# A change to a kernel

A Trainium2 kernel in raw Bass. Each change is traced through the code before it is run; then its result is given, and at the end why.

## The inputs

The reference program's inputs, by name, type and shape:

~~~text
L0_attn_x: float32 [1, 4096, 256]
L0_attn_W_kqv: float32 [256, 768]
L0_ffn_gate_weight: float32 [64, 256]
L0_ffn_e_bias: float32 [64]
L0_ffn_w1: float32 [64, 128, 256]
L0_ffn_w2: float32 [64, 256, 128]
L0_ffn_w3: float32 [64, 128, 256]
L0_ffn_shared_gate: float32 [256, 256]
L0_ffn_shared_up: float32 [256, 256]
L0_ffn_shared_down: float32 [256, 256]
L0_c: float32 [1, 256]
L0_wmod: float32 [256, 1536]
L1_attn_w_q: float32 [16, 16, 16]
L1_attn_w_k: float32 [16, 16, 16]
L1_attn_w_v: float32 [16, 16, 16]
L1_ffn_Wq: float32 [256, 512]
L1_ffn_Wk: float32 [256, 512]
L1_ffn_Wv: float32 [256, 512]
L1_ffn_Wqa: float32 [256, 64]
L1_ffn_Wqb: float32 [64, 512]
L1_ffn_Wka: float32 [256, 64]
L1_ffn_Wkb: float32 [64, 512]
L1_ffn_Wg1a: float32 [256, 16]
L1_ffn_Wg1b: float32 [16, 512]
L1_ffn_bg1: float32 [512]
L1_ffn_Wg2a: float32 [256, 16]
L1_ffn_Wg2b: float32 [16, 512]
L1_ffn_bg2: float32 [512]
L1_ffn_We: float32 [256, 4]
L1_ffn_Wga: float32 [256, 64]
L1_ffn_Wgb: float32 [64, 512]
L1_ffn_norm_w: float32 [64]
L1_ffn_Wo: float32 [512, 256]
L1_c: float32 [1, 256]
L1_wmod: float32 [256, 1536]
~~~

## The kernel

This version passes the check below. Parts that the changes do not touch are left out, as marked.

~~~python
from contextlib import ExitStack, contextmanager
import concourse.bass as bass
from concourse import mybir
P = 128
T = 4096
D = 256
KD = D // P
NT = T // P
CH = 512
NC = T // CH
TC = CH // P
LN_EPS = 1e-5
# ... lines 13 to 20 left out
SA, CA, GA, SB, CB, GB = range(6)
E = 64
# ... lines 23 to 25 left out
TOPK = 8
# ... lines 27 to 34 left out
def fresh_semaphores(nc, prefix):
    taken = []
    def sem(name):
        taken.append(nc.alloc_semaphore(prefix + name))
        return taken[-1]
    yield sem
    nc.clear_and_free_semaphores(taken)
    nc.all_engine_barrier()
def hold(eng, semaphore, value, passed):
    eng.wait_ge(semaphore, value)
    eng.sem_inc(passed, 1)
def modulation(nc, mod, ident, identb, c_in, w_in):
    with ExitStack() as ctx:
        sb = lambda n, s, d=F32: ctx.enter_context(nc.sbuf_tensor("mod_" + n, s, d))
        sem = ctx.enter_context(fresh_semaphores(nc, "mod_"))
# ... lines 50 to 59 left out
        ps = [[ctx.enter_context(nc.psum_tensor(f"ps_mod{l}{n}", [P, CH], F32)) for n in range(3)] for l in range(2)]
        c_loaded, w_loaded, c_exped, ones_set, id_clear, wide_ready, mod_summed, dve_step, ident_set = (
            sem(n) for n in ("c_loaded", "w_loaded", "c_exped", "ones_set", "id_clear", "wide_ready", "mod_summed",
                             "dve_step", "ident_set"))
        with nc.Block() as block:
# ... lines 65 to 79 left out
            def _(act):
                act.wait_ge(c_loaded, 32)
                act.activation(c_exp[:, :, :], c_col[:, :, :], ACT.Exp, scale=-1.0).then_inc(c_exped, 1)
            @block.vector
            def _(dve):
                n = [0]
                def link(ins):
                    n[0] += 1
                    ins.then_inc(dve_step, 1)
                    dve.wait_ge(dve_step, n[0])
# ... lines 90 to 133 left out
AUX = BIAS + 2 * NPR
LAID = AUX + NPART * HD0
KROWS = AUX + 3 * HD0
def norm_chunk(dve, step, passed, base, x, stats, aggr, rstd, h, scale, shift, order=lambda ap: ap, out=None):
    for j in range(TC):
        last = dve.bn_stats(stats[:, j, :], x[:, j, :])
# ... lines 140 to 142 left out
        last = dve.bn_aggr(aggr[:, j, :], stats[:, j, :])
    last.then_inc(step, 1)
    dve.wait_ge(step, base + 2)
    dve.tensor_scalar_add(rstd[:, :], aggr[:, :, 1], LN_EPS).then_inc(step, 1)
    dve.wait_ge(step, base + 4)
    dve.reciprocal(rstd[:, :], rstd[:, :]).then_inc(step, 1)
    dve.wait_ge(step, base + 5)
    for j in range(TC):
        last = dve.tensor_scalar(h[:, j, :], x[:, j, :], aggr[:, j, 0:1], rstd[:, j:j + 1], ALU.subtract, ALU.mult)
# ... lines 152 to 154 left out
    dve.tensor_tensor(h[:, :, :], h[:, :, :], wide(scale), ALU.mult).then_inc(step, 1)
    dve.wait_ge(step, base + 7)
    dve.tensor_tensor(h[:, :, :] if out is None else out, order(h[:, :, :]), order(wide(shift)),
                      ALU.add).then_inc(step, 1)
    dve.wait_ge(step, base + 8)
NORM_STEPS = 8
def sqrt_chunk(act, step, base, rstd):
    act.wait_ge(step, base + 3)
    act.activation(rstd[:, :], rstd[:, :], ACT.Sqrt).then_inc(step, 1)
# ... lines 164 to 171 left out
def project_heads(nc, xres, mod, ident, x_in, w_in, q_laid, k_laid, v_aug, k_aux, q_aux):
    with ExitStack() as ctx:
        sb = lambda n, s, d=F32: ctx.enter_context(nc.sbuf_tensor("proj_" + n, s, d))
        pb = lambda n, s, d=F32: ctx.enter_context(nc.psum_tensor("proj_" + n, s, d))
        sem = ctx.enter_context(fresh_semaphores(nc, "proj_"))
# ... lines 177 to 179 left out
        stats, aggr, rstd = sb("stats", [P, TC, 6]), sb("aggr", [P, TC, 2]), sb("rstd", [P, TC])
# ... lines 181 to 185 left out
        w_loaded, aux_set = sem("w_loaded"), sem("aux_set")
        x_loaded = [sem(f"x_loaded{i}") for i in range(2)]
        norm_step, hT_summed, hT_copied, dve_passed, sp_passed = (
            sem(n) for n in ("norm_step", "hT_summed", "hT_copied", "dve_passed", "sp_passed"))
        qk_summed, qk_high, qk_parts, v_set, v_summed, v_copied = (
            sem(n) for n in ("qk_summed", "qk_high", "qk_parts", "v_set", "v_summed", "v_copied"))
        parts_stored = [sem(f"parts_stored{b}") for b in range(4)]
        v_stored = [sem(f"v_stored{i}") for i in range(2)]
        NB = 4
        cols = [D, D + P, 0, P]
        with nc.Block() as block:
            @block.sync
            def _(sp):
                x_view = x_in.rearrange("a (n p) d -> p (a n) d", p=P)
                sp.dma_start(w[:, :, :], w_in.rearrange("(k p) n -> p k n", p=P)).then_inc(w_loaded, 16)
                with sp.Fori(0, NC // 2) as t:
                    for i in range(2):
                        sp.wait_ge(x_loaded[i], 16 * t)
                        tiles = bass.ds((2 * t + i) * TC, TC)
                        sp.dma_start(xres[:, tiles, :], x_view[:, tiles, :]).then_inc(x_loaded[i], 16)
                for laid, aux in ((k_laid, k_aux), (q_laid, q_aux)):
                    sp.dma_start(laid[:, 0:AUX, :], aux).then_inc(aux_set, 16)
                with sp.Fori(0, NC) as c:
                    for b in range(NB):
                        laid = q_laid if b < 2 else k_laid
                        hold(sp, qk_parts, NB * (c + 1) + b + 1, sp_passed)
                        for i in range(NPART):
                            rows = laid[b % 2 * (H0 // 2):(b % 2 + 1) * (H0 // 2), AUX + i * HD0:AUX + (i + 1) * HD0,
                                        bass.ds(c * CH, CH)]
                            sp.dma_start(rows, parts[b][:, i, :].bitcast(F32)).then_inc(parts_stored[b], 16)
# ... lines 216 to 226 left out
            def _(act):
# ... lines 228 to 232 left out
                def chunk(c, t, i, another):
                    for b in range(NB):
                        act.wait_ge(qk_summed, NB * c + b + 1)
                        act.wait_ge(parts_stored[b], 16 * NPART * c)
                        act.activation(parts[b][:, 0, :], psQ[b][:, :], ACT.Copy,
                                       scale=SCALE0 if b < 2 else 1.0).then_inc(qk_high, 1)
# ... lines 239 to 261 left out
            def _(dve):
                dve.sem_inc(qk_parts, NB)
# ... lines 264 to 268 left out
                def chunk(c, t, i, another):
                    for b in range(NB):
                        dve.wait_ge(qk_high, NB * c + b + 1)
                        dve.scalar_tensor_tensor(out=parts[b][:, 1, :], in0=psQ[b][:, :],
                                                 scalar=SCALE0 if b < 2 else 1.0, in1=parts[b][:, 0, :].bitcast(F32),
                                                 op0=ALU.mult, op1=ALU.subtract).then_inc(qk_parts, 1)
# ... lines 275 to 280 left out
            def _(pe):
                pe.sem_inc(hT_summed, KD)
                pe.sem_inc(v_summed, 2)
# ... lines 284 to 321 left out
class Chain:
    def __init__(self, eng, semaphore, base=0, passed=None, always=False):
        self.eng, self.semaphore, self.base, self.n, self.passed, self.always = eng, semaphore, base, 0, passed, always
    def __call__(self, ins, held=False):
        self.n += 1
        ins.then_inc(self.semaphore, 1)
        self.eng.wait_ge(self.semaphore, self.base + self.n)
        if self.passed is not None and (held or self.always):
            self.eng.sem_inc(self.passed, 1)
class Routing:
    def __init__(self, keep):
        sb = lambda n, s, d=F32: keep("route_" + n, s, d)
        ngt = TC * NGRP
        self.pay, self.tok = sb("pay", [P, TC, PAY]), sb("tok", [P, TC * D])
        self.o = [sb(f"o{g}", [P, CH]) for g in range(NG)]
        self.wr, self.bias = sb("wr", [P, KD, E]), sb("e_bias_wide", [P, E])
        self.rden, self.stats = sb("rden", [P, TC, H0]), sb("stats", [P, TC, 6])
        self.aggr, self.rstd = sb("aggr", [P, TC, 2]), sb("rstd", [P, TC])
        self.scores, self.biased = sb("scores", [P, TC, E]), sb("biased", [P, TC, E])
# ... lines 341 to 346 left out
        self.best, self.mask, self.maskb = sb("best", [P, TC, TOPK]), sb("mask", [P, TC, E]), sb("maskb", [P, TC, E], BF16)
        self.wsum, self.ranks = sb("wsum", [P, TC]), sb("ranks", [P, 2, TC, E])
        self.key8, self.none8 = sb("key8", [P, TC, TOPK]), sb("none8", [P, TC, TOPK])
        self.now = sb("now", [P, TC, TOPK], I32)
        self.taken, self.first_row, self.spare = sb("taken", [P, E]), sb("first_row", [P, E]), sb("spare", [P, 1])
        self.below = sb("below", [P, NGRP, NGRP])
        self.prior, self.onesb = sb("prior", [P, P], BF16), sb("onesb", [P, P], BF16)
        self.power, self.eps = sb("power", [P, TC]), sb("eps", [P, TC])
    def heads(self):
        return self.tok[:, :].rearrange("p (n d) -> p n d", n=TC)
    def turned(self):
        return self.tok[:, :].rearrange("p (k n) -> p k n", k=KD)
def every_tile(row):
    return row.unsqueeze(1).to_broadcast([P, TC, row.shape[-1]])
def divide_heads(dve, link, r, j, ps):
    heads = ps.rearrange("p (h w) -> p h w", h=H0)
    link(dve.reciprocal(r.rden[:, j, :], heads[:, :, HD0]))
    return dve.tensor_tensor(r.heads()[:, j, :].rearrange("p (h d) -> p h d", h=H0), heads[:, :, 0:HD0],
                             r.rden[:, j, :].unsqueeze(2).to_broadcast([P, H0, HD0]), ALU.mult)
def row_statistics(dve, link, r, x):
    for j in range(TC):
        last = dve.bn_stats(r.stats[:, j, :], x(j))
    link(last, held=True)
    for j in range(TC):
        last = dve.bn_aggr(r.aggr[:, j, :], r.stats[:, j, :])
    return last
# ... lines 373 to 383 stand in the diff
    (h0, l0), (h1, m1, l1) = (high[0], low[0]), (high[1], high[2], low[1])
    dve.tensor_tensor(h1[:, :, :], h0[:, :, 0:n], h0[:, :, n:2 * n], ALU.max)
    dve.tensor_tensor(m1[:, :, :], h0[:, :, 0:n], h0[:, :, n:2 * n], ALU.min)
    link(dve.tensor_tensor(l1[:, :, :], l0[:, :, 0:n], l0[:, :, n:2 * n], ALU.max))
    link(dve.tensor_tensor(l1[:, :, :], l1[:, :, :], m1[:, :, :], ALU.max))
def group_extremes(dve, link, r):
    link(dve.tensor_tensor(r.biased[:, :, :], r.scores[:, :, :], every_tile(r.bias[:, :]), ALU.add))
# ... lines 391 to 394 left out
def group_order(dve, link, r):
    pair_extremes(dve, link, r, (r.hi2, r.hi3, r.mid3), (r.lo2, r.lo3), 1)
    link(dve.tensor_tensor(r.gsum[:, :, :].rearrange("p n (g a) -> p (n g) a", a=1), r.hi3[:, :, :], r.lo3[:, :, :],
                           ALU.add))
    other = r.gsum[:, :, :].unsqueeze(2).to_broadcast([P, TC, NGRP, NGRP])
    own = r.gsum[:, :, :].unsqueeze(3).to_broadcast([P, TC, NGRP, NGRP])
    dve.tensor_tensor(r.ahead[:, :, :, :], other, own, ALU.is_gt)
    return dve.tensor_tensor(r.tied[:, :, :, :], other, own, ALU.is_equal)
def open_groups(eng, link, r):
    link(eng.tensor_tensor(r.tied[:, :, :, :], r.tied[:, :, :, :],
                           r.below[:, :, :].unsqueeze(1).to_broadcast([P, TC, NGRP, NGRP]), ALU.mult))
    link(eng.tensor_tensor(r.ahead[:, :, :, :], r.ahead[:, :, :, :], r.tied[:, :, :, :], ALU.add))
    for w in (4, 2):
        link(eng.tensor_tensor(r.ahead[:, :, :, 0:w], r.ahead[:, :, :, 0:w], r.ahead[:, :, :, w:2 * w], ALU.add))
    link(eng.tensor_tensor(r.rank[:, :, :], r.ahead[:, :, :, 0], r.ahead[:, :, :, 1], ALU.add))
    link(eng.tensor_scalar(r.rank[:, :, :], r.rank[:, :, :], float(TOPG), None, ALU.is_lt))
    return eng.tensor_tensor(r.open[:, :, :].rearrange("p n (g e) -> p n g e", g=NGRP),
                             r.biased[:, :, :].rearrange("p n (g e) -> p n g e", g=NGRP),
                             r.rank[:, :, :].unsqueeze(3).to_broadcast([P, TC, NGRP, GE]), ALU.mult)
def best_experts(dve, link, r):
    for n in range(TC):
        last = dve.max(out=r.best[:, n, :], in_=r.open[:, n, :])
    link(last, held=True)
    for n in range(TC):
        last = dve.match_replace(out=r.picked[:, n, :], in_to_replace=r.best[:, n, :], in_values=r.open[:, n, :],
                                 imm_value=TAKEN)
# ... lines 421 to 424 left out
def weight_sums(dve, link, r):
    link(dve.tensor_reduce(r.wsum[:, :], r.pay[:, :, D:D + E], AX, ALU.add))
    link(dve.tensor_scalar_add(r.wsum[:, :], r.wsum[:, :], 1e-20))
    return dve.reciprocal(r.wsum[:, :], r.wsum[:, :])
def weights_and_places(eng, link, r, ahead_here, in_tiles):
    weights = r.pay[:, :, D:D + E]
    base, pos, fits = r.biased, r.picked, r.open
    link(eng.tensor_scalar(r.wsum[:, :], r.wsum[:, :], ROUTE_SCALE, None, ALU.mult))
    eng.tensor_tensor(weights, weights, r.wsum[:, :].unsqueeze(2).to_broadcast([P, TC, E]), ALU.mult)
    link(eng.tensor_tensor(base[:, 1, :], in_tiles[:, 0, :], r.taken[:, :], ALU.add))
    eng.tensor_tensor(pos[:, 0, :], ahead_here[:, 0, :], r.taken[:, :], ALU.add)
    for n in range(2, TC):
        link(eng.tensor_tensor(base[:, n, :], in_tiles[:, n - 1, :], base[:, n - 1, :], ALU.add))
    eng.tensor_tensor(r.taken[:, :], in_tiles[:, TC - 1, :], base[:, TC - 1, :], ALU.add)
    link(eng.tensor_tensor(pos[:, 1:TC, :], ahead_here[:, 1:TC, :], base[:, 1:TC, :], ALU.add))
    link(eng.tensor_scalar(fits[:, :, :], pos[:, :, :], float(CAP), None, ALU.is_lt))
    eng.tensor_tensor(fits[:, :, :], fits[:, :, :], r.mask[:, :, :], ALU.mult)
    link(eng.tensor_tensor(pos[:, :, :], pos[:, :, :], every_tile(r.first_row[:, :]), ALU.add))
    return eng.tensor_tensor(pos[:, :, :], pos[:, :, :], fits[:, :, :], ALU.mult)
def chosen_slots(dve, link, r):
    for n in range(TC):
        last = dve.max(out=r.key8[:, n, :], in_=r.picked[:, n, :])
    link(last)
    link(dve.tensor_scalar(r.none8[:, :, :], r.key8[:, :, :], 0.0, None, ALU.is_equal))
    link(dve.scalar_tensor_tensor(out=r.key8[:, :, :], in0=r.none8[:, :, :], scalar=r.spare[:, 0:1],
                                  in1=r.key8[:, :, :], op0=ALU.mult, op1=ALU.add))
    return dve.tensor_scalar_add(r.now[:, :, :], r.key8[:, :, :], -1.0)
def send_rows(pool, r, x_rows, scattered):
    for n in range(TC):
        for k in range(TOPK):
            pool.indirect_dma_start(out=x_rows, out_offset=bass.IndirectOffsetOnAxis(
                ap=r.now[:, n, k:k + 1].bitcast(U32), axis=0), in_=r.pay[:, n, :], in_offset=None,
                bounds_check=SLOTS - 1, oob_is_err=False).then_inc(scattered, 16)
def routing_constants(pool, r, const_set):
# ... lines 459 to 469 left out
    pool.iota(r.first_row[:, :], pattern=[[CAP, E]], base=1, channel_multiplier=0,
              allow_small_or_imprecise_dtypes=True).then_inc(const_set, 1)
    pool.iota(r.spare[:, :], pattern=[[0, 1]], base=SLOTS + 1, channel_multiplier=1,
              allow_small_or_imprecise_dtypes=True).then_inc(const_set, 1)
ROUTE_CONSTANTS = 10
# ... lines 475 to 482 stand in the diff
def extras_ahead(g, u):
    return sum(1 for xg, xk in EXTRA if xg < g or xg == g and unit_at(xk) < u)
def unit_place(c, g, d, u):
    ahead = g + d - 1
    if isinstance(c, int) and NG * c + ahead < 0:
# ... lines 488 to 490 left out
    if isinstance(block, int) and block == 0:
        return place
    return place + len(EXTRA) * (block - 1) + extras_ahead(row, u)
def extra_place(c, i):
    g, k = EXTRA[i]
# ... lines 496 to 502 stand in the diff
        sb = lambda n, s, d=F32: ctx.enter_context(nc.sbuf_tensor("attn_" + n, s, d))
        pb = lambda n, s, d=F32: ctx.enter_context(nc.psum_tensor("attn_" + n, s, d))
        sem = ctx.enter_context(fresh_semaphores(nc, "attn_"))
        keys = [sb(f"keys{i}", [P, NPR, T], F32R) for i in range(2)]
        quer = [sb(f"quer{g}", [P, NPR, CH], F32R) for g in range(NG)]
# ... lines 508 to 516 left out
        k_loaded = [[sem(f"k_loaded{i}{b}") for b in range(4)] for i in range(2)]
        q_loaded = [sem(f"q_loaded{g}") for g in range(NG)]
        v_loaded = [sem(f"v_loaded{b}") for b in range(4)]
        unit_summed, unit_read, max_ready, high_ready, low_ready, rows_turned, rows_stored, rows_loaded = (
            sem(n) for n in ("unit_summed", "unit_read", "max_ready", "high_ready", "low_ready", "rows_turned",
                             "rows_stored", "rows_loaded"))
# ... lines 523 to 532 stand in the diff
        with nc.Block() as block:
            @block.sync
            def _(sp):
                def load_keys(g, b):
                    i, n = g % 2, slice(b * QUART * P, (b + 1) * QUART * P)
# ... lines 538 to 543 left out
                def load_queries(c, g):
                    n = bass.ds(c * CH, CH)
# ... lines 546 to 555 left out
                def set_rows(s, g):
                    hold(sp, rows_turned, s + 1, sp_passed)
                    sp.dma_start(m_rows.rearrange("(ct b i) -> b ct i", b=4, i=P // 4),
                                 mturned[:, :]).then_inc(rows_stored, 16)
                    hold(sp, rows_stored, 16 * (s + 1), sp_passed)
                    for h in range(2):
                        rows = m_rows.rearrange("(h r q) -> h r q", h=2, q=CH)[h]
                        at = slice(h * HALF + BIAS, h * HALF + AUX)
                        sp.dma_start(quer[g][at, :, :].bitcast(F32),
                                     rows.unsqueeze(1).to_broadcast([AUX - BIAS, NPR, CH])).then_inc(rows_loaded, 16)
                def step(c, g, last):
                    s = NG * c + g
                    for b in range(4):
# ... lines 569 to 573 left out
                        if not (last and g == NG - 1):
                            hold(sp, pv_done, 2 * (NT * s + (b + 1) * QUART + 2), sp_passed)
                            load_vals((g + 1) % NG, b)
                    if not last:
                        hold(sp, score_ready, EXPS * (s + 1), sp_passed)
# ... lines 579 to 597 left out
            def _(pool):
# ... lines 599 to 604 left out
                for b in range(SLOTS // step_rows):
                    pool.wait_ge(unit_read, 2 + UNITS + 16 * (b + 1))
                    pool.dma_start(x_rows[b * step_rows:(b + 1) * step_rows, :].rearrange("(p r) d -> p r d", p=P),
                                   zeros[:, :].unsqueeze(1).to_broadcast([P, CLEAR_ROWS, PAY])).then_inc(cleared, 16)
                pool.dma_start(y_rows[SLOTS:SLOTS + SPARE, :], zeros[:, 0:D]).then_inc(cleared, 16)
                pool.wait_ge(cleared, 16 * (SLOTS // step_rows + 1))
# ... lines 611 to 635 stand in the diff
                    hold(pool, scattered, SENT * c, pool_passed)
                    assert link.n == POOL_LINKS, link.n
                with pool.Fori(1, NC) as c:
                    route(c)
            @block.scalar
            def _(act):
# ... lines 642 to 650 left out
                def router_exp(c):
                    act.wait_ge(unit_read, read(c, LOGITS))
                    act.activation(r.scores[:, :, :], r.scores[:, :, :], ACT.Exp, scale=-1.0).then_inc(r_exped, 1)
                def step(c, g, first):
                    s = NG * c + g
                    exps(s, g, 0)
                    if not (first and g == 0):
                        if not first and g == 1:
                            act.wait_ge(unit_summed, summed(c, HEADS + 1))
# ... lines 660 to 671 left out
            def _(dve):
                high, low = (mrows[:, :].rearrange("p (c i t) -> p c i t", c=HG, i=BIAS)[:, :, i, :] for i in range(BIAS))
                combos = mmax[:, :].rearrange("p (c t) -> p c t", c=HG)
                def maxima(s, i, place):
                    dve.wait_ge(unit_read, place + 3)
# ... lines 677 to 681 left out
                def low_part(s):
                    dve.wait_ge(high_ready, s + 1)
                    dve.scalar_tensor_tensor(out=low, in0=combos, scalar=-1.0, in1=high.bitcast(F32), op0=ALU.mult,
                                             op1=ALU.subtract).then_inc(low_ready, 1)
                def turn(s, first):
                    dve.wait_ge(low_ready, s + 1)
                    if not first:
                        dve.wait_ge(rows_stored, 16 * s)
                    dve.transpose(mturned[:, :], mrows[:, :].bitcast(F32)).then_inc(rows_turned, 1)
                def heads(c, i, link):
                    dve.wait_ge(unit_summed, summed(c, HEADS + i))
# ... lines 693 to 700 stand in the diff
                    dve.tensor_copy(r.turned()[:, k, :], ps_max[extra_buffer(TURN + k)][:, 0, :]).then_inc(unit_read, 1)
                def logits(c):
                    dve.wait_ge(unit_summed, summed(c, LOGITS))
                    dve.tensor_copy(r.scores[:, :, :].rearrange("p n e -> p (n e)"),
                                    ps_max[extra_buffer(LOGITS)][:, 0, 0:TC * E]).then_inc(unit_read, 1)
                def sigmoid(c, link):
                    dve.wait_ge(r_exped, c)
                    link(dve.tensor_scalar_add(r.scores[:, :, :], r.scores[:, :, :], 1.0))
                    link(dve.reciprocal(r.scores[:, :, :], r.scores[:, :, :]))
# ... lines 710 to 718 stand in the diff
                def ranks(c, link):
                    dve.wait_ge(unit_summed, summed(c, RANKS))
# ... lines 721 to 730 stand in the diff
                        i = [(xg, unit_at(xk)) for xg, xk in EXTRA].index((g, u))
                        if i < TURN:
                            heads(c, i, link)
                        elif i < LOGITS:
                            copy_h(c, i - TURN)
                        elif i == LOGITS:
# ... lines 737 to 745 stand in the diff
                    s = NG * c + g + d
                    i = (g + d) % 2
                    for u in range(UNITS):
                        kb, row = divmod(u, TC * NPR)
                        tile, pair = divmod(row, NPR)
# ... lines 751 to 753 left out
                        dve.tensor_reduce(mpart[i][:, kb, TC * pair + tile::TC * NPR], ps_max[buffer][:, :, :], AX,
                                          ALU.max).then_inc(unit_read, 1)
# ... lines 756 to 769 left out
                def chunk(c, steps=NG):
                    link = Chain(dve, dve_step, DVE_LINKS * (c - 1), dve_passed)
                    for g in range(steps):
                        units(c, g, 1, link=link)
                    assert link.n == DVE_LINKS, link.n
# ... lines 775 to 782 left out
            def _(pe):
                pe.sem_inc(unit_read, 2)
                pe.sem_inc(pv_done, 4)
                pe.sem_inc(exp_done, 2)
                def unit_half(c, g, d, u, h):
# ... lines 788 to 796 left out
                    pe.wait_ge(unit_read, place + 1)
# ... lines 798 to 826 left out
                def extra(c, i):
                    ps = ps_max[extra_buffer(i)]
                    pe.wait_ge(unit_read, extra_place(c, i) + 1)
# ... lines 830 to 835 left out
                    elif i < LOGITS:
                        k = i - TURN
                        pe.wait_ge(pay_set, c)
                        for j in range(TC):
                            mm = pe.transpose(ps[:, 0, j * P:(j + 1) * P], r.pay[:, j, k * P:(k + 1) * P], ident[:, :])
                    elif i == LOGITS:
                        pe.wait_ge(unit_read, read(c, TURN + 1))
# ... lines 843 to 846 left out
                    else:
                        pe.wait_ge(mask_set, c)
# ... lines 849 to 906 left out
def shared_expert(nc, xres, mod, ident, hT_rows, x_rows, r, slots, w_gate, w_up, w_down):
    with ExitStack() as ctx:
        sb = lambda n, s, d=F32: ctx.enter_context(nc.sbuf_tensor("disp_" + n, s, d))
        pb = lambda n, s, d=F32: ctx.enter_context(nc.psum_tensor("disp_" + n, s, d))
        sem = ctx.enter_context(fresh_semaphores(nc, "disp_"))
# ... lines 912 to 921 left out
        h_loaded = [sem(f"h_loaded{i}") for i in range(HB)]
        (w_loaded, o_turned, o_read, dve_step, pool_step, x_added, stats_set, rstd_set, pay_set, h_turned, h_copied,
         r_summed, r_exped, mask_set, rank_summed, weighted, slots_set, scattered, gu_summed, gated, act_done, down_summed,
         down_read, shared_added) = (
            sem(n) for n in ("w_loaded o_turned o_read dve_step pool_step x_added stats_set rstd_set pay_set h_turned "
# ... lines 927 to 930 left out
        with nc.Block() as block:
# ... lines 932 to 944 left out
            def _(pool):
                link = Chain(pool, pool_step)
                pool.wait_ge(stats_set, 1)
                inverse_deviation(pool, link, r).then_inc(rstd_set, 1)
                pool.wait_ge(slots_set, 1)
                link(pool.tensor_copy(slots[:, last_rows, :], r.now[:, :, :]))
                send_rows(pool, r, x_rows, scattered)
                pool.wait_ge(scattered, SENT)
            @block.scalar
            def _(act):
# ... lines 955 to 964 left out
                act.activation(r.scores[:, :, :].rearrange("p n e -> p (n e)"), psR[:, 0:TC * E], ACT.Exp,
                               scale=-1.0).then_inc(r_exped, 1)
# ... lines 967 to 969 left out
            def _(dve):
# ... lines 971 to 977 left out
                def add_shared(c):
                    for m in range(2):
                        rows = xres[:, c * TC + 2 * m:c * TC + 2 * m + 2, :]
# ... lines 981 to 985 left out
                        dve.tensor_tensor(rows, rows, part[m][:, :, :], ALU.add).then_inc(shared_added, 1)
# ... lines 987 to 993 left out
                row_statistics(dve, link, r, xrow).then_inc(stats_set, 1)
                dve.wait_ge(rstd_set, 1)
                normalised_rows(dve, link, r, xrow, mod).then_inc(pay_set, 1)
                multiply(0)
                dve.wait_ge(r_exped, 1)
# ... lines 999 to 1004 left out
                expert_mask(dve, r).then_inc(mask_set, 1)
                dve.wait_ge(mask_set, 1)
# ... lines 1007 to 1012 left out
                chosen_slots(dve, link, r).then_inc(slots_set, 1)
# ... lines 1014 to 1020 left out
            def _(pe):
# ... lines 1022 to 1050 left out
                pe.wait_ge(pay_set, 1)
# ... lines 1052 to 1063 left out
                pe.wait_ge(mask_set, 1)
# ... lines 1065 to 1071 left out
def experts(nc, ident, x_rows, y_rows, w13, w2t):
    with ExitStack() as ctx:
        sb = lambda n, s, d=F32: ctx.enter_context(nc.sbuf_tensor("exp_" + n, s, d))
        pb = lambda n, s, d=F32: ctx.enter_context(nc.psum_tensor("exp_" + n, s, d))
        sem = ctx.enter_context(fresh_semaphores(nc, "exp_"))
# ... lines 1077 to 1089 left out
        w13_loaded, w2_loaded, x_loaded, y_stored = (
            [sem(f"{n}{i}") for i in range(2)] for n in ("w13_loaded", "w2_loaded", "x_loaded", "y_stored"))
        (sp_passed, dve_passed, xT_summed, xT_copied, h_summed, gated, h_done, y_summed, y_copied, w_picked) = (
            sem(n) for n in ("sp_passed", "dve_passed", "xT_summed", "xT_copied", "h_summed", "gated", "h_done",
# ... lines 1094 to 1108 left out
        with nc.Block() as block:
            @block.sync
            def _(sp):
                def load_w13(e, i):
                    sp.dma_start(w1w3[i][:, :, :, :].rearrange("p m k f -> p (m k f)"),
                                 w13[bass.ds(e, 1)].rearrange("a p n -> p (a n)")).then_inc(w13_loaded[i], 16)
                def load_w2(e, i):
                    sp.dma_start(w2[i][:, :], w2t[bass.ds(e, 1)].rearrange("a f h -> f (a h)")).then_inc(w2_loaded[i], 16)
# ... lines 1117 to 1149 left out
                for i in range(2):
                    sp.wait_ge(y_stored[i], 16 * E // 2)
# ... lines 1152 to 1165 left out
            def _(dve):
                dve.sem_inc(y_copied, CT)
                def pick(e, t, i):
# ... lines 1169 to 1178 left out
                def scale(e, t, i):
                    dve.wait_ge(w_picked, e + 1)
                    dve.wait_ge(y_stored[i], 16 * t)
                    dve.wait_ge(y_summed, CT * (e + 1))
                    for c in range(CT):
                        dve.tensor_scalar(y[i][:, c, :], psY[i][:, c, :], wrow[i][:, c:c + 1], None,
                                          ALU.mult).then_inc(y_copied, 1)
# ... lines 1186 to 1229 left out
BLK = CH
AHEAD1 = TC + 2
def rope_attention(nc, xres, slots, y_rows, mod_before, mod, ident, w_blocks, cos_t, sin_t):
    with ExitStack() as ctx:
        sb = lambda n, s, d=F32: ctx.enter_context(nc.sbuf_tensor("ra_" + n, s, d))
        pb = lambda n, s, d=F32: ctx.enter_context(nc.psum_tensor("ra_" + n, s, d))
        sem = ctx.enter_context(fresh_semaphores(nc, "ra_"))
# ... lines 1237 to 1240 left out
        rows, total = ([sb(f"{n}{i}", s) for i in range(2)] for n, s in (("rows", [P, TOPK, D]), ("total", [P, D])))
# ... lines 1242 to 1244 left out
        stats, aggr, rstd = sb("stats", [P, TC, 6]), sb("aggr", [P, TC, 2]), sb("rstd", [P, TC])
        row = [sb(f"row{i}", [P, T]) for i in range(2)]
        mask = sb("mask", [P, BLK + (TC - 1) * P])
# ... lines 1248 to 1256 left out
        w_loaded, t_loaded = sem("w_loaded"), sem("t_loaded")
        gathered = [sem(f"gathered{i}") for i in range(2)]
        (rows_read, sum_step, norm_step, hT_summed, hT_copied, ab_summed, ab_read, rot_step, v_summed, v_copied) = (
            sem(n) for n in ("rows_read", "sum_step", "norm_step", "hT_summed", "hT_copied", "ab_summed", "ab_read",
                             "rot_step", "v_summed", "v_copied"))
        (mask_step, s_summed, s_copied, s_masked, top_ready, exped, t_turned, t_copied, o_summed, o_read, step) = (
            sem(n) for n in ("mask_step", "s_summed", "s_copied", "s_masked", "top_ready", "exped", "t_turned",
# ... lines 1264 to 1266 left out
        before = lambda s: sum(blocks(n) for n in range(s))
        plain = lambda s: before(s) - s
        following = lambda s: s // TC + 1 if s // TC + 1 < NC else None
        with nc.Block() as block:
# ... lines 1271 to 1279 left out
            def _(pool):
                pool.memset(mask[:, :], 0.0).then_inc(mask_step, 1)
# ... lines 1282 to 1294 left out
            def _(pe):
# ... lines 1296 to 1302 left out
                def heads(c, n):
                    b, x = n % KD, n // KD
                    if n == 0:
                        pe.wait_ge(hT_copied, KD * (c + 1))
                    else:
                        pe.wait_ge(ab_read, NAB * c + n)
                    pe.matmul(psR[0][:, :], w[:, 2 * x, b, :], hT[:, b, :], start=True, stop=True)
                    pe.matmul(psR[1][:, :], w[:, 2 * x + 1, b, :], hT[:, b, :], start=True, stop=True).then_inc(ab_summed, 1)
# ... lines 1311 to 1319 left out
                def scores(s):
# ... lines 1321 to 1387 left out
            def _(act):
# ... lines 1389 to 1406 left out
                def exps(s):
# ... lines 1408 to 1411 left out
                    act.activation(row[s % 2][:, 0:width], row[s % 2][:, 0:width], ACT.Exp, bias=top[s % 2][:, 0:1],
                                   scale=SCALE1, accum_out=den[s % 2][:, 0:1]).then_inc(exped, 1)
# ... lines 1414 to 1431 left out
            def _(dve):
                link = Chain(dve, step)
                summing = Chain(dve, sum_step)
                def sum_rows(n):
                    dve.wait_ge(gathered[n % 2], 16 * TOPK * (n // 2 + 1))
                    dve.tensor_reduce(total[n % 2][:, :], rows[n % 2][:, :, :].rearrange("p k d -> p d k"), AX,
                                      ALU.add).then_inc(rows_read, 1)
# ... lines 1439 to 1441 left out
                def statistics(c):
# ... lines 1443 to 1451 left out
                    dve.tensor_scalar_add(rstd[:, :], aggr[:, :, 1], LN_EPS).then_inc(norm_step, 1)
                def normalise(c):
# ... lines 1454 to 1459 left out
                    dve.reciprocal(rstd[:, :], rstd[:, :]).then_inc(norm_step, 1)
# ... lines 1461 to 1466 left out
                    dve.tensor_tensor(h, h, wide(mod[:, CA, :]), ALU.mult).then_inc(norm_step, 1)
                    dve.wait_ge(norm_step, base + 7)
                    dve.wait_ge(hT_summed, KD * c)
                    dve.tensor_tensor(h_head[:, :, :].rearrange("p n (h q) -> p n q h", h=H1), by_head(h),
                                      by_head(wide(mod[:, SA, :])), ALU.add).then_inc(norm_step, 1)
                def rotate(c, n):
# ... lines 1473 to 1481 left out
                    dve.tensor_tensor(out, out, turned[:, n % 2, :], ALU.add).then_inc(rot_step, 1)
                def maximum(s):
# ... lines 1484 to 1493 left out
                    dve.tensor_tensor(last, psS[(before(s) + nb - 1) % 2][:, :], mask[:, at:at + BLK],
                                      ALU.add).then_inc(s_masked, 1)
# ... lines 1496 to 1565 left out
DK = 64
KDV = HL * DK
NE = 4
GC = P // 2
# ... lines 1570 to 1576 left out
def low_rank(nc, xres, mod, ident, hT_d, low_d, m2_d, emT_d, emask, erw, tri, cen, w_low, w_e):
    with ExitStack() as ctx:
        sb = lambda n, s, d=F32: ctx.enter_context(nc.sbuf_tensor("low_" + n, s, d))
        pb = lambda n, s, d=F32: ctx.enter_context(nc.psum_tensor("low_" + n, s, d))
        sem = ctx.enter_context(fresh_semaphores(nc, "low_"))
# ... lines 1582 to 1585 left out
        stats, aggr, rstd = sb("stats", [P, TC, 6]), sb("aggr", [P, TC, 2]), sb("rstd", [P, TC])
# ... lines 1587 to 1730 left out
def linear_attention(nc, xres, mod, ident, hT_d, low_d, m2_d, emT_d, emask, erw, tri, cen, w_qkv, w_up, biases, norm_w, w_o, out):
    with ExitStack() as ctx:
        sb = lambda n, s, d=F32: ctx.enter_context(nc.sbuf_tensor("gla_" + n, s, d))
        pb = lambda n, s, d=F32: ctx.enter_context(nc.psum_tensor("gla_" + n, s, d))
        sem = ctx.enter_context(fresh_semaphores(nc, "gla_"))
# ... lines 1736 to 1760 left out
        sq, on = sb("sq", [P, HL, DK]), sb("on", [P, HL, DK])
# ... lines 1762 to 1798 left out
        with nc.Block() as block:
# ... lines 1800 to 2091 left out
            def _(pe):
# ... lines 2093 to 2142 left out
                def scores(tile, kind):
# ... lines 2144 to 2163 left out
                def decay_sums(tile):
# ... lines 2165 to 2167 left out
                    for b in range(NPAIR):
                        for odd in range(2):
                            rows, head = slice(odd * DK, odd * DK + DK), slice((2 * b + odd) * DK, (2 * b + odd + 1) * DK)
                            pe.matmul(pdec[rows, b, 0, :], ls[i][:, 0, head], halves[:, :], start=True, stop=True)
                    for b in range(NPAIR):
                        for odd in range(2):
                            rows, head = slice(odd * DK, odd * DK + DK), slice((2 * b + odd) * DK, (2 * b + odd + 1) * DK)
# ... lines 2175 to 2177 left out
                def keys_values(tile):
# ... lines 2179 to 2181 left out
                    for b in range(NPAIR):
                        for e in range(NS):
                            for odd in range(2):
                                head, rows = slice((2 * b + odd) * DK, (2 * b + odd + 1) * DK), slice(odd * DK, odd * DK + DK)
# ... lines 2186 to 2188 left out
                def intra(tile):
# ... lines 2190 to 2193 left out
                    for hh in range(HL):
                        for a in (a1, a2):
                            for late in range(2):
                                rows = slice(late * GC, late * GC + GC)
# ... lines 2198 to 2235 left out
def program(nc, x, w_kqv, c0, wmod0, w_router, e_bias, w_gate, w_up, w_down, w13, w2t, c1, wmod1, w_rope, cos_t,
            sin_t, w_low, w_experts, w_qkv, w_lora_up, b_g1, b_g2, norm_w, w_o, k_aux, q_aux, out):
    dram = lambda name, shape, dt=F32: nc.dram_tensor(name, shape, dt).ap()
    with ExitStack() as whole:
        keep = lambda ctx, n, s, d=F32: ctx.enter_context(nc.sbuf_tensor(n, s, d))
        mod = [keep(whole, f"mod{l}", [P, 6, D]) for l in range(2)]
        ident, identb = keep(whole, "ident", [P, P]), keep(whole, "identb", [P, P], BF16)
        xres = keep(whole, "xres", [P, NT, D])
# ... lines 2244 to 2308 left out
~~~

## The check

Each version is built for the chip and then run in the instruction-level simulator with its race detector on. The run must end, and the outputs must be finite and agree with the reference within bounds. A version can fail by a data race, a semaphore race, a deadlock, NaN or inf, wrong values, a read of memory that it has not written, or a refusal by the build. The simulator fills memory that was never written with NaN and refuses most reads of bytes that still belong to an earlier tile.

## Change 1, to the kernel above

~~~diff
--- before.py
+++ after.py
@@ -373,11 +373,13 @@
 def inverse_deviation(pool, link, r):
     link(pool.tensor_tensor(r.rstd[:, :], r.aggr[:, :, 1], r.eps[:, :], ALU.add))
     return pool.tensor_tensor(r.rstd[:, :], r.rstd[:, :], r.power[:, :], ALU.pow)
+def centred_rows(eng, r, x):
+    for j in range(TC):
+        last = eng.tensor_scalar(r.pay[:, j, 0:D], x(j), r.aggr[:, j, 0:1], r.rstd[:, j:j + 1], ALU.subtract, ALU.mult)
+    return last
 def normalised_rows(eng, link, r, x, mod):
     h = r.pay[:, :, 0:D]
-    for j in range(TC):
-        last = eng.tensor_scalar(r.pay[:, j, 0:D], x(j), r.aggr[:, j, 0:1], r.rstd[:, j:j + 1], ALU.subtract, ALU.mult)
-    link(last)
+    link(centred_rows(eng, r, x))
     link(eng.tensor_tensor(h, h, every_tile(mod[:, CB, :]), ALU.mult))
     return eng.tensor_tensor(h, h, every_tile(mod[:, SB, :]), ALU.add)
 def pair_extremes(dve, link, r, high, low, n):
@@ -475,8 +477,9 @@
 EXTRA = ((0, 4), (0, 6), (0, 20), (0, 22), (1, 6), (2, 6))
 HEADS, TURN, LOGITS, RANKS = 0, 2, 4, 5
 EXP_TILE = 9
-STATS_AT, SIGMOID_AT, EXTREMES_AT, ORDER_AT, PICK_AT, MASK_AT, WSUM_AT, SLOTS_AT = (
-    (0, 13), (1, 11), (1, 13), (1, 14), (1, 22), (1, 23), (2, 7), (2, 16))
+ADD_AT, STATS_AT, CENTRE_AT, SCALE_AT, SHIFT_AT, SIGMOID_AT, EXTREMES_AT, ORDER_AT = (
+    (0, 8), (0, 10), (0, 13), (0, 14), (0, 15), (1, 11), (1, 13), (1, 14))
+OPEN_AT, PICK_AT, MASK_AT, WSUM_AT, PLACE_AT, SLOTS_AT = (1, 16), (1, 18), (1, 19), (1, 20), (2, 8), (2, 10)
 assert len(EXTRA) % 2 == 0
 def unit_at(k):
     return AHEAD + 2 * k + 1
@@ -496,7 +499,7 @@
     return UNITS * (NG * c + g + 1) + unit_at(k) + 1 + len(EXTRA) * (c - 1) + i
 def extra_buffer(i):
     return (unit_at(EXTRA[i][1]) + 1 + i) % 2
-DVE_LINKS, POOL_LINKS = 21, 19
+DVE_LINKS, POOL_LINKS = 43, 2
 SENT = 16 * TC * TOPK
 def bias_attention(nc, q_laid, k_laid, m_rows, v_aug, x_rows, y_rows, hT_rows, xres, mod, ident, r, slots, w_router, e_bias):
     with ExitStack() as ctx:
@@ -523,10 +526,10 @@
         score_ready, exp_done, pv_done, o_copied, sp_passed, pool_passed, dve_passed = (
             sem(n) for n in ("score_ready", "exp_done", "pv_done", "o_copied", "sp_passed", "pool_passed", "dve_passed"))
         zeros_set, cleared, w_loaded, const_set = (sem(n) for n in ("zeros_set", "cleared", "w_loaded", "const_set"))
-        (dve_step, pool_step, x_added, stats_set, pay_set, h_stored, r_exped, scored, opened, mask_set, weighted, wsum_set,
-         pos_set, slots_set, scattered) = (
-            sem(n) for n in ("dve_step pool_step x_added stats_set pay_set h_stored r_exped scored opened mask_set "
-                             "weighted wsum_set pos_set slots_set scattered").split())
+        (dve_step, pool_step, stats_set, rstd_set, pay_set, h_stored, r_exped, mask_set, slots_set,
+         scattered) = (
+            sem(n) for n in ("dve_step pool_step stats_set rstd_set pay_set h_stored r_exped mask_set slots_set "
+                             "scattered").split())
         LK, LQ, LR = 4 * 16, 4 * 16, 2 * 16
         summed = lambda c, i: extra_place(c, i) + 1
         read = lambda c, i: extra_place(c, i) + 3
@@ -611,25 +614,11 @@
                 pool.wait_ge(w_loaded, 32)
                 def route(c):
                     link = Chain(pool, pool_step, POOL_LINKS * (c - 1), pool_passed, always=True)
-                    rows = xres[:, bass.ds((c - 1) * TC, TC), :]
-                    hold(pool, unit_read, read(c, HEADS + 1), pool_passed)
-                    link(pool.tensor_tensor(r.heads(), r.heads(), every_tile(mod[:, GA, :]), ALU.mult))
-                    pool.tensor_tensor(r.heads(), rows, r.heads(), ALU.add).then_inc(x_added, 1)
-                    hold(pool, x_added, c, pool_passed)
-                    pool.tensor_copy(rows, r.heads())
                     hold(pool, stats_set, c, pool_passed)
-                    link(inverse_deviation(pool, link, r))
-                    normalised_rows(pool, link, r, lambda j: r.heads()[:, j, :], mod).then_inc(pay_set, 1)
+                    inverse_deviation(pool, link, r).then_inc(rstd_set, 1)
                     hold(pool, unit_read, read(c, TURN + 1), pool_passed)
                     pool.dma_start(hT_rows[:, :, bass.ds((c - 1) * CH, CH)], r.turned()).then_inc(h_stored, 16)
                     hold(pool, h_stored, 16 * c, pool_passed)
-                    hold(pool, scored, c, pool_passed)
-                    open_groups(pool, link, r).then_inc(opened, 1)
-                    hold(pool, mask_set, c, pool_passed)
-                    pool.tensor_tensor(r.pay[:, :, D:D + E], r.scores[:, :, :], r.mask[:, :, :],
-                                       ALU.mult).then_inc(weighted, 1)
-                    hold(pool, wsum_set, c, pool_passed)
-                    weights_and_places(pool, link, r, r.ranks[:, 0, :, :], r.ranks[:, 1, :, :]).then_inc(pos_set, 1)
                     hold(pool, slots_set, c, pool_passed)
                     link(pool.tensor_copy(slots[:, bass.ds((c - 1) * TC, TC), :], r.now[:, :, :]))
                     send_rows(pool, r, x_rows, scattered)
@@ -693,8 +682,24 @@
                     for half_ in range(2):
                         last = divide_heads(dve, link, r, 2 * i + half_, ps_max[extra_buffer(HEADS + i)][:, half_, :])
                     last.then_inc(unit_read, 1)
+                def add_heads(c, link):
+                    rows = xres[:, bass.ds((c - 1) * TC, TC), :]
+                    dve.wait_ge(unit_read, read(c, HEADS + 1))
+                    link(dve.tensor_tensor(r.heads(), r.heads(), every_tile(mod[:, GA, :]), ALU.mult))
+                    link(dve.tensor_tensor(r.heads(), rows, r.heads(), ALU.add), held=True)
+                    dve.tensor_copy(rows, r.heads())
+                def centre(c, link):
+                    dve.wait_ge(rstd_set, c)
+                    link(centred_rows(dve, r, lambda j: r.heads()[:, j, :]))
+                def scale(c, link):
+                    h = r.pay[:, :, 0:D]
+                    link(dve.tensor_tensor(h, h, every_tile(mod[:, CB, :]), ALU.mult))
+                def shift(c, link):
+                    h = r.pay[:, :, 0:D]
+                    dve.tensor_tensor(h, h, every_tile(mod[:, SB, :]), ALU.add).then_inc(pay_set, 1)
                 def statistics(c, link):
-                    hold(dve, x_added, c, dve_passed)
+                    dve.wait_ge(dve_step, DVE_LINKS * (c - 1) + link.n)
+                    dve.sem_inc(dve_passed, 1)
                     row_statistics(dve, link, r, lambda j: r.heads()[:, j, :]).then_inc(stats_set, 1)
                 def copy_h(c, k):
                     dve.wait_ge(unit_summed, summed(c, TURN + k))
@@ -710,9 +715,10 @@
                 def extremes(c, link):
                     group_extremes(dve, link, r)
                 def order(c, link):
-                    group_order(dve, link, r).then_inc(scored, 1)
+                    link(group_order(dve, link, r))
+                def open_(c, link):
+                    link(open_groups(dve, link, r), held=True)
                 def pick(c, link):
-                    hold(dve, opened, c, dve_passed)
                     best_experts(dve, link, r)
                 def mask(c, link):
                     expert_mask(dve, r).then_inc(mask_set, 1)
@@ -721,10 +727,14 @@
                     dve.tensor_copy(r.ranks[:, :, :, :].rearrange("p a n e -> p (a n e)"),
                                     ps_max[extra_buffer(RANKS)][:, 0, :]).then_inc(unit_read, 1)
                 def sums(c, link):
-                    dve.wait_ge(weighted, c)
-                    weight_sums(dve, link, r).then_inc(wsum_set, 1)
+                    hold(dve, h_stored, 16 * c, dve_passed)
+                    dve.wait_ge(mask_set, c)
+                    link(dve.tensor_tensor(r.pay[:, :, D:D + E], r.scores[:, :, :], r.mask[:, :, :], ALU.mult))
+                    link(weight_sums(dve, link, r))
+                def places(c, link):
+                    dve.wait_ge(unit_read, read(c, RANKS))
+                    link(weights_and_places(dve, link, r, r.ranks[:, 0, :, :], r.ranks[:, 1, :, :]), held=True)
                 def set_slots(c, link):
-                    hold(dve, pos_set, c, dve_passed)
                     chosen_slots(dve, link, r).then_inc(slots_set, 1)
                 def pieces(c, g, u, link):
                     if (g, u) in (((xg, unit_at(xk))) for xg, xk in EXTRA):
@@ -737,9 +747,11 @@
                             logits(c)
                         else:
                             ranks(c, link)
-                    for (at_g, at_k), piece in ((STATS_AT, statistics), (SIGMOID_AT, sigmoid), (EXTREMES_AT, extremes),
-                                                (ORDER_AT, order), (PICK_AT, pick), (MASK_AT, mask), (WSUM_AT, sums),
-                                                (SLOTS_AT, set_slots)):
+                    for (at_g, at_k), piece in ((ADD_AT, add_heads), (STATS_AT, statistics), (CENTRE_AT, centre),
+                                                (SCALE_AT, scale), (SHIFT_AT, shift), (SIGMOID_AT, sigmoid),
+                                                (EXTREMES_AT, extremes), (ORDER_AT, order), (OPEN_AT, open_),
+                                                (PICK_AT, pick), (MASK_AT, mask), (WSUM_AT, sums),
+                                                (PLACE_AT, places), (SLOTS_AT, set_slots)):
                         if (g, u) == (at_g, unit_at(at_k)):
                             piece(c, link)
                 def units(c, g, d, behind=True, first=False, link=None):
~~~

### Trace

1. The diff, hunk by hunk.
 - `centred_rows` is split out of `normalised_rows`. It touches `r.pay`, `r.aggr`, `r.rstd`.
 - The `*_AT` table gains ADD, CENTRE, SCALE, SHIFT, OPEN, PLACE, and some places move.
 - `DVE_LINKS, POOL_LINKS` go from 21, 19 to 43, 2.
 - Semaphores `x_added, scored, opened, weighted, wsum_set, pos_set` go; `rstd_set` comes.
 - Pool `route` keeps the inverse deviation, hT store, slots copy and scatter.
 - DVE gains `add_heads, centre, scale, shift`; `statistics` waits on `dve_step`.
 - `order` links its result; `open_` runs `open_groups` on DVE; `pick` loses its hold.
 - `sums` waits on `h_stored` and `mask_set` and forms the weights; `places` is new; `set_slots` loses its hold.
 - The dispatch table lists fourteen pieces.

2. Do the link counts match the asserts? Old DVE printed links: heads 4, statistics 1, sigmoid 2, order 3, sums 2, slots 3, so 15; partly unseen extremes, pick and mask therefore give 6 of the old 21. New: heads 4, add 2, statistics 1, centre 1, scale 1, sigmoid 2, order 4, open 6+1, sums 1+2+1, places 7+1, slots 3, which is 37. Adding 6 gives 43. Pool: `inverse_deviation` 1 and slots copy 1, giving 2. Both asserts hold, and the bases `DVE_LINKS * (c - 1)` give 0, 43, ..., 258 for c = 1, 2, ..., 7.

3. Does `statistics` wait for a reachable value? At that point `link.n` is 4+2 = 6, so c=1 waits for 6, c=4 for 135, c=7 for 264. The second link of `add_heads` already raised and awaited the same number. Redundant and reachable.

4. `add_heads` runs at (0,8), after the heads at (0,4) and (0,6). It waits on `read(c, HEADS + 1)`, which the second heads piece's `last.then_inc(unit_read, 1)` feeds earlier in DVE order. The product is linked, the sum is linked, then `dve.tensor_copy(rows, r.heads())` is unlinked. Who overwrites `tok` afterwards? `copy_h` at (0,20), on the same strict FIFO engine, after linked `centre`; the copy precedes several awaited DVE completions. `xres` rows of chunk c-1 are touched by no other printed access in this block.

5. Does `centre` see `rstd` and a free `pay`? `dve.wait_ge(rstd_set, c)` is met only by the second Pool op of `inverse_deviation(...).then_inc(rstd_set, 1)`, one increment per chunk. Pool reached it after `hold(pool, stats_set, c, ...)`, so `aggr` is complete. For c=2 it also came after `hold(pool, scattered, SENT * 1, ...)`, so the scatter DMAs of chunk 1 no longer read `pay` or `now`. That closes the write-after-read that moving the writer to DVE opens.
 In `centre`, the `aggr` scalars were written by DVE, and the Trainium skill's VectorE page warns that a same-engine scalar operand can be stale without a semaphore. Here the chain `stats_set` to `rstd_set` supplies one.

6. `scale` follows a linked `centre`, and `shift` follows a linked `scale`. `shift` raises `pay_set`, for which the PE transposes wait. They fall at (0,13), (0,14), (0,15), before TURN at (0,20), so PE is not asked before DVE produces.

7. Could the constants be unready? `below`, `first_row` and `taken` are now read by DVE. Pool sets them up before `route`; its `const_set` wait is in left-out lines. Pool's `w_loaded` wait is printed ahead of `route`. DVE's first such reads follow `rstd_set` of c=1, which Pool raises after that preamble. PE's use of `wr` likewise follows `pay_set`, which follows `rstd_set`. Pool formerly read the same constants itself at this point of its program, and DVE read `spare` through a Pool semaphore; the new chain starts no earlier.

8. Is `tok` safe against the hT store? Chunk c stores `r.turned()` by DMA, and chunk c+1's heads write `tok` on DVE. Formerly DVE learned of the store through Pool's later semaphores, now removed. `sums` now has `hold(dve, h_stored, 16 * c, dve_passed)` at (1,20), before the next chunk's (0,4). For c=1 it waits for 16, for c=7 for 112. The store needs only the TURN reads at (0,20) and (0,22), already passed, so the wait ends.

9. Routing arithmetic. `order` is linked, so `tied` and `ahead` are complete before `open_` at (1,16); `open_groups` links each dependent step and its result, then `pick` at (1,18) reads `r.open`. `sums` waits for `mask_set` c before reading `mask`, links the weights before `tensor_reduce`, and links the reciprocal. `places` at (2,8) waits on the RANKS copy made at (2,6).
 Inside: `base[1]` is linked before `base[2]`, `base[2]` before `base[3]`, and `taken` reads the linked `base[3]`. The unlinked `fits` product is followed by the linked `pos` addition before both are multiplied. `pos[:, 0, :]` precedes later links. `taken` is overwritten after its readers, behind the awaited links of `base[2]` and `base[3]`. `biased`, `picked` and `open` are reused after `pick` and `mask`. The final product is linked and held, and `max` in `set_slots` at (2,10) follows.

10. Does removing holds leave an unordered reader? `pick`'s producer moved to DVE with `held=True`; `set_slots`' producer likewise. `slots_set` follows all DVE writes of `pay` and `now`, so the Pool scatter sees finished rows. `dve_passed` counts rise, but no printed wait uses that semaphore.

11. Deadlock? DVE at chunk 1 blocks at (0,13) on `rstd_set`. Pool must first pass the clearing waits on `unit_read`; the old `statistics` blocked on Pool's `x_added` at the same place (0,13), after the same preamble, so the required unit count is no later than before. At later chunks Pool needs only `scattered` and `stats_set` of (0,10). No cycle appears.

12. Legality. Four-dimensional broadcasts on DVE already occur in `group_order`, and the added operands are in SBUF. Dynamic `xres` slices on DVE with register waits are an encoding not shown elsewhere in this block; nothing printed refuses them. The shared expert still gets the same `normalised_rows` sequence.

13. Weighing: no fault followed to failure. The riskiest new access is DVE's write of `pay` beside the preceding chunk's scatter, closed by `dve.wait_ge(rstd_set, c)` behind Pool's `scattered` hold; next is `tok` beside the hT store, closed by the `h_stored` hold. The forecast is a pass, with residual doubt over left-out lines that might name a removed semaphore.

Verdict before the run: it passes the check (chance of passing: 85 in 100).

### Result

The version passed the check. It also gave the right result on a Trainium2 chip.

## Why change 1 passed

A near version failed with a data race:

~~~text
RaceCondition: Single-core race (core 0)
WRITE(route_tok) without proper synchronization with prior op READ(route_tok) that updates attn_h_stored to 16, but this WRITE only waited on attn_h_stored >= 0. The prior op is SDMA packets on SWDGE queue 0 (qPoolDynamic) engines 0,1,2,3,4,5,6,7,8,9,10,11,12,13,14,15 (#19 on engine 0).
[cut]
~~~

From that version to this one:

~~~diff
--- before.py
+++ after.py
@@ -728,4 +728,5 @@
                                     ps_max[extra_buffer(RANKS)][:, 0, :]).then_inc(unit_read, 1)
                 def sums(c, link):
+                    hold(dve, h_stored, 16 * c, dve_passed)
                     dve.wait_ge(mask_set, c)
                     link(dve.tensor_tensor(r.pay[:, :, D:D + E], r.scores[:, :, :], r.mask[:, :, :], ALU.mult))
~~~

The easiest place to break is `route_tok`. Pool issues `pool.dma_start(hT_rows..., r.turned()).then_inc(h_stored, 16)`, which reads `tok`. DVE then writes `tok` again when `divide_heads` fills `r.heads()` for the next chunk.

Before the change, DVE's `hold(dve, opened, c, dve_passed)` also covered this store: Pool raised `opened` only after `hold(pool, h_stored, 16 * c, pool_passed)`. Moving `open_groups` to DVE removes that wait. The next `rstd_set` is too late, since the heads at (0, 4) precede `centre` at (0, 13).

The line `hold(dve, h_stored, 16 * c, dve_passed)` in `sums` restores the order. It waits for 16 at c = 1, in chunk 1's (1, 20), before chunk 2's (0, 4), and for 112 at c = 7.

Without that line, the message reports a write of `route_tok` against a read that updates `attn_h_stored` to 16, while the write had waited only for 0. The writer is likely chunk 2's `divide_heads`; the message does not name it. The deciding rule behind the message: the overwriting engine must be ordered after the reading DMA's completion, for instance by its own wait for the DMA's count or by a wait on a semaphore that another engine raised after waiting for it. The DMA skill page agrees that only the full 16 means the whole transfer is done.

The trace in hindsight. The forecast was right. Step 8 decided it: it noticed that DVE's knowledge of the store had come through removed Pool semaphores, and closed the gap with the `h_stored` hold, 16 to 112. The near version's message confirms exactly that hazard.

Recounting gives 37 printed DVE links plus 6, so 43; Pool 2; and `statistics` waits of 6, 135 and 264, as traced. 

Steps 2 and 7 leaned on left-out lines, for the 6 links in extremes, pick and mask, and for the `const_set` wait. The pass settles that the assert holds and that no left-out line trips over a removed semaphore.

To carry over. When work moves from one engine to another and its handshakes go, list what each removed wait also ordered, such as a DMA still reading a buffer that the receiving engine refills in the next chunk, and find the wait that now covers it.
